# A change to a kernel

A Trainium2 kernel in raw Bass. Each change is traced through the code before it is run; then its result is given, and at the end why.

## The inputs

From the reference program:

~~~python
kernel_name = 'mk_perceiver_d1_seqx_r8_b7f3fa'
~~~

The reference program's inputs, by name, type and shape:

~~~text
x: float32 [16, 64, 128]
ctx_1024: float32 [16, 1601, 128]
L0_xattn_Wq: float32 [128, 128]
L0_xattn_bq: float32 [128]
L0_xattn_Wk: float32 [128, 128]
L0_xattn_bk: float32 [128]
L0_xattn_Wv: float32 [128, 128]
L0_xattn_bv: float32 [128]
L0_xattn_Wo: float32 [128, 128]
L0_xattn_bo: float32 [128]
L0_attn_ln1_w: float32 [128]
L0_attn_ln1_b: float32 [128]
L0_attn_ln2_w: float32 [128]
L0_attn_ln2_b: float32 [128]
L0_attn_in_proj_w: float32 [644, 128]
L0_attn_conv_w: float32 [384, 4]
L0_attn_conv_b: float32 [384]
L0_attn_dt_bias: float32 [4]
L0_attn_A_log: float32 [4]
L0_attn_D_param: float32 [4]
L0_attn_norm_w: float32 [256]
L0_attn_out_proj_w: float32 [128, 256]
L0_attn_fc_w: float32 [512, 128]
L0_attn_fc_b: float32 [512]
L0_attn_proj_w: float32 [128, 512]
L0_attn_proj_b: float32 [128]
L0_ffn_centroid: float32 [8, 128]
L0_ffn_Wg: float32 [8, 128, 342]
L0_ffn_bg: float32 [8, 342]
L0_ffn_W1: float32 [8, 128, 342]
L0_ffn_b1: float32 [8, 342]
L0_ffn_W2: float32 [8, 342, 128]
L0_ffn_b2: float32 [8, 128]
~~~

## The kernel

This version passes the check below. Parts that the changes do not touch are left out, as marked.

~~~python
from contextlib import ExitStack
import concourse.bass as bass
from concourse import mybir
ALU = mybir.AluOpType
ACT = mybir.ActivationFunctionType
AX = mybir.AxisListType
F32 = mybir.dt.float32
BF16 = mybir.dt.bfloat16
P = 128
B, LQ, LK = 16, 64, 1601
H, HD = 16, 8
T = B * LQ
NT = T // P
EPS = 1e-5
G = 4
GH = H // G
PAIR = 2 * HD
TERM = 3 * PAIR
HALVES = (0, 64)
NK = (LK + P - 1) // P
CH = 401
LKP = NK * P
LKS = 1632
VW, VH = GH * HD + 2, GH - 1
NPROB, NSCORE, NSLOT, NQ = 4, 3, 3, 4
PREFETCH = 3
LEAD = 5
M_LOW, M_SIGN, M_FIRST = 2, 3, 4
V_STEPS, K_STEPS = (2, 5), (6, 8)
H_STEP, L_STEP, C_STEPS = 1, 3, (8, 9, 11, 12)
TAIL = 10
NSPARE = 4
V_BK, V_BQ, V_LN1W, V_LN1B, V_LN2W, V_LN2B = 0, 1, 5, 6, 7, 8
V_CW, V_CB, V_D, V_NW, V_FCB = 9, 21, 24, 26, 28
V_BQL = 32
NV = 36
R_BV, R_BO, R_PB, R_ALOG, R_DTB = 0, 128, 256, 384, 388
NR = 392
MH = 4
E, NH, HT = 8, 3, 114
DT_LAST = 15
def keys_of(k):
    return min(P, LK - k * P)
def units_at(i, k):
    found = []
    for b in (i + 1, i + 2):
        lead = {1: 0, 2: 3}.get(b, LEAD)
        found += [(b, u) for u in range(16) if 1 <= b < B and
# ... lines 49 to 56 stand in the diff
    at = NK * (i - B + 2) + k - TAIL
    found = [("w", p, 0) for p in range(3) if at == 5 * p + 5]
    found += [("s", p, at - 5 * p) for p in range(3) if at in (5 * p, 5 * p + 1)]
    return found + [("o", p, 0) for p in range(3) if at == 5 * p + 4]
TOKENS = (0, P, 512, T)
# ... lines 62 to 68 stand in the diff
def ring_order():
    order = [("k", 0, 0), ("k", 0, 1), ("x", 0, 0), ("q", 0, 0)]
    order += [("m", 0, u) for u in range(16)] + [("t", 0, 0), ("v", 2, 0), ("v", 2, 1)]
    for i in range(B):
        for k in range(NK):
            order += [("m",) + unit for unit in units_at(i, k)[:1]]
            if k in V_STEPS and 0 < i < B - 2:
                order += [("v", i + 2, V_STEPS.index(k))]
            order += [("k",) + half for half in keys_at(i, k)]
            order += [("m",) + unit for unit in units_at(i, k)[1:]]
            if k == turn_step(i) and i + 1 < B:
                order += [("t", i + 1, 0)]
            order += [what for what in tail_at(i, k) if what[0] != "w" and what[2] == 0]
    return order
RING = {what: n for n, what in enumerate(ring_order())}
def by_act(what):
    kind, b, _ = what
    return kind == "x" or kind == "k" and b > 0
def emptied(what):
    n = sum(by_act(o) == by_act(what) for o in ring_order()[:RING[what] + 1])
    return by_act(what), n
EMPTIED = {what: emptied(what) for what in ring_order()}
HOLDERS = ring_order()
def spend(pe, out, lhs, rhs, times):
    for _ in range(times):
        pe.matmul(out, lhs, rhs, start=True, stop=True)
def attention(nc, A, keep):
    with ExitStack() as ctx:
        def sb(name, shape, dt=F32):
            return ctx.enter_context(nc.sbuf_tensor(name, shape, dt))
        def pb(name, shape, dt=F32):
            return ctx.enter_context(nc.psum_tensor(name, shape, dt))
        def sem(name):
            return ctx.enter_context(nc.semaphore(name))
        wq = sb("wq", [P, G, P])
        wkv = sb("wkv", [P, 2, P])
        wkv_hi = sb("wkv_hi", [P, 2, P], BF16)
        wkv_lo = sb("wkv_lo", [P, 2, P], BF16)
        one = sb("one", [P, 1])
        nident = sb("nident", [P, P])
        bq_exp = sb("bq_exp", [P, G])
        stats = sb("stats", [P, NT, 6])
        mean_var = sb("mean_var", [P, NT, 2])
        rstd = sb("rstd", [P, NT])
        shift_x = sb("shift_x", [P, NT])
        xn = sb("xn", [P, NT, P])
        xnT = sb("xnT", [P, T])
        root_of_one = sb("root_of_one", [P, 1])
        q_terms = sb("q_terms", [P, G, T], BF16)
        ctx_in = sb("ctx_in", [P, 2, LK])
        ctx_hi = sb("ctx_hi", [P, 2, LKP], BF16)
        ctx_lo = sb("ctx_lo", [P, 2, LKP], BF16)
        k_full = sb("k_full", [P, 4 * CH])
        k_hi = sb("k_hi", [P, LKS], BF16)
        k_lo = sb("k_lo", [P, LKS], BF16)
        k_stack = sb("k_stack", [P, NSLOT, G, LKS], BF16)
        q_cur = sb("q_cur", [P, NQ, G, 2, LQ], BF16)
        values = sb("values", [P, NSLOT, NK, G * VW])
        probs = sb("probs", [P, NPROB, H * LQ])
        half_max = sb("half_max", [P, 2, 2, G, 4])
        row_max = sb("row_max", [P, 16])
        ones_in = sb("ones_in", [2 * NSLOT * G, LKS], BF16)
        shift_hi = sb("shift_hi", [16, P], BF16)
        shift = sb("shift", [16, P], BF16)
        o_tok, oT = xn[:, 0:4, :], xn[:, 4:8, :]
        sel_in = xnT[0:3 * MH, 0:MH * P]
        o_rden = sb("o_rden", [P, 2, H])
        wide = pb("wide", [P, 2, 1024])
        score = pb("score", [P, NSCORE, 512])
        sums = pb("sums", [P, 512])
        q_full = keep.sums
        s_x = sem("s_x")
        s_const = sem("s_const")
        s_wkv = sem("s_wkv")
        s_later = sem("s_later")
        s_ctx = [sem(f"s_ctx{i}") for i in range(2)]
        s_ones = sem("s_ones")
        s_one = sem("s_one")
        s_wsplit = sem("s_wsplit")
        s_init = sem("s_init")
# ... lines 149 to 160 left out
        s_spare = sem("s_spare")
        s_spare_out = sem("s_spare_out")
        s_first = sem("s_first")
        s_splithi = sem("s_splithi")
        s_split = sem("s_split")
        s_wide = sem("s_wide")
        s_by_act = sem("s_by_act")
        s_by_dve = sem("s_by_dve")
# ... lines 169 to 195 left out
        def half_free(e, what):
            n = RING[what]
# ... lines 198 to 200 left out
        def filled(e, what):
            e.wait_ge(s_wide, RING[what] + 1)
            return RING[what] % 2
# ... lines 204 to 206 left out
        def spare_made(e, what):
            e.wait_ge(s_spare, SPARE[what] + 1)
# ... lines 209 to 213 left out
        def _(sp):
# ... lines 215 to 230 left out
            def load(i, b, quarters=range(4)):
                if b == 2:
                    sp.wait_ge(s_low0, 2)
                else:
                    sp.wait_ge(s_split, b - 2)
# ... lines 236 to 244 left out
                    sp.wait_ge(s_khi0, 2)
                else:
                    sp.wait_ge(s_khi, b)
                for t in range(2):
                    if t:
                        at_step(i, H_STEP)
                    for half in HALVES:
                        at = half + PAIR * t
                        sp.dma_start(k_stack[at:at + PAIR, n, :, :], k_hi[half:half + 64, :]).then_inc(done, 16)
                at_step(i, L_STEP)
                if b == 0:
                    sp.wait_ge(s_klo0, 2)
                else:
                    sp.wait_ge(s_klo, b)
                for half in HALVES:
                    at = half + PAIR * 2
                    sp.dma_start(k_stack[at:at + PAIR, n, :, :], k_lo[half:half + 64, :]).then_inc(done, 16)
            def put_shift(b):
                sp.wait_ge(s_qcur, 2 * (b + 1))
                sp.wait_ge(s_shift, b + 1)
                for p, half in enumerate(HALVES):
                    sp.dma_start(q_cur[half + TERM:half + TERM + 2, b % NQ].rearrange("p g h q -> p (g h q)"),
                                 shift[8 * p:8 * p + 8, :]).then_inc(s_shin, 16)
            def load_experts(i, k, m, r):
                if m < 2:
                    sp.wait_ge(s_split, B - 1)
                else:
                    sp.wait_ge(s_expert, 2 * (m - 1))
                at_step(i, k)
                rows = slice(32 * r, 32 * r + 32)
                sp.dma_start(ctx_in[rows, m % 2, 0:4 * NH * HT],
                             A["wgu"][rows, 2 * m:2 * m + 2].rearrange("p e g c -> p (e g c)")).then_inc(
                    s_stage[m % 2], 16)
            for i in range(-2, B):
                if i + 2 < B:
                    stack(i, i + 2)
                if i == -2:
                    load(i, 2)
                if i == -1:
                    load(i, 3)
                if i == 0:
                    load_later()
                if 4 <= i + 5 < B:
                    load(i, i + 5, (0, 1))
                if i == B - 4:
                    sp.dma_start(sel_in, A["sel"].rearrange("k h c -> k (h c)")).then_inc(s_selin, 16)
                if i == B - 4:
                    for r in range(4):
                        load_experts(i, 4 + r, 0, r)
                    load_experts(i, 8, 1, 0)
                if i == B - 3:
                    for r in range(4):
                        load_experts(i, 4 + r, 2, r)
                    load_experts(i, 8, 3, 0)
                if 1 <= i + 1 < B:
                    put_shift(i + 1)
                if 4 <= i + 5 < B:
                    load(i, i + 5, (2, 3))
                if i == B - 4:
                    for r in range(1, 4):
                        load_experts(i, 9 + r, 1, r)
                if i == B - 3:
                    for r in range(1, 4):
                        load_experts(i, 9 + r, 3, r)
            sp.wait_ge(s_later, 7 * 16)
        @block.gpsimd
        def _(pool):
            pool.memset(one[:], 1.0).then_inc(s_one, 1)
            pool.wait_ge(s_one, 1)
            pool.wait_ge(s_wkv, 16)
            pool.tensor_tensor(wkv_hi[:], wkv[:], one[:].unsqueeze(2).to_broadcast([P, 2, P]),
                               ALU.mult).then_inc(s_wsplit, 1)
            pool.wait_ge(s_wsplit, 1)
            pool.tensor_tensor(wkv_lo[:], wkv[:], wkv_hi[:], ALU.subtract).then_inc(s_wsplit, 1)
            def split(b):
                n = b % 2
                pool.wait_ge(s_ctx[n], 16 + 64 * (b // 2))
                if b < 4:
                    if b >= 2:
                        spare_made(pool, ("v", b - 2, 3))
# ... lines 325 to 333 stand in the diff
                pool.wait_ge(s_splithi, b)
# ... lines 335 to 341 stand in the diff
                pool.wait_ge(*stacks_of(b - 1))
                pool.tensor_tensor(k_hi[:, 0:LK], k_full[:, 0:LK], one[:].to_broadcast([P, LK]),
                                   ALU.mult).then_inc(s_khi, 1)
                pool.wait_ge(s_khi, b)
                pool.tensor_tensor(k_lo[:, 0:LK], k_full[:, 0:LK], k_hi[:, 0:LK], ALU.subtract).then_inc(s_klo, 1)
            def lay_queries(b):
                if b >= NQ:
                    pool.wait_ge(s_score, 2 * NK * (b - NQ + 1))
                if b == 0:
                    is_empty(pool, ("q", 0, 0))
                if b in QUERIES_OF:
                    pool.wait_ge(s_qlow, LATE_Q.index(QUERIES_OF[b]) + 1)
                for r in range(2):
                    pool.tensor_scalar(q_cur[:, b % NQ, :, r, :], q_terms[:, :, LQ * b:LQ * b + LQ],
                                       keep.marks[:, r:r + 1], None, ALU.mult).then_inc(s_qcur, 1)
            def low_queries(what):
                _, part, g = what
                toks = slice(TOKENS[part], TOKENS[part + 1])
                spare_emptied(pool, what)
                pool.tensor_tensor(q_terms[:, g, toks], q_full[:, g, toks], q_terms[:, g, toks],
                                   ALU.subtract).then_inc(s_qlow, 1)
            pool.wait_ge(s_norm, 1)
            split(1)
            lay_queries(0)
            split_keys(1)
            lay_queries(1)
# ... lines 368 to 376 stand in the diff
                if i + 4 < B:
                    split(i + 4)
                if i + PREFETCH < B:
                    split_keys(i + PREFETCH)
                    lay_queries(i + PREFETCH)
            def split_experts(m):
                pool.wait_ge(s_stage[m % 2], 64 * (m // 2 + 1))
                got = ctx_in[:, m % 2, 0:4 * NH * HT]
                hi = keep.w_hi[:, 2 * m:2 * m + 2].rearrange("p e g c -> p (e g c)")
                lo = keep.w_lo[:, 2 * m:2 * m + 2].rearrange("p e g c -> p (e g c)")
                pool.tensor_tensor(hi, got, one[:].to_broadcast([P, 4 * NH * HT]), ALU.mult).then_inc(s_expert, 1)
                pool.wait_ge(s_expert, 2 * m + 1)
                pool.tensor_tensor(lo, got, hi, ALU.subtract).then_inc(s_expert, 1)
            split_experts(0)
            split_experts(1)
            pool.wait_ge(s_later, 7 * 16)
            pool.wait_ge(s_xn, NT)
            pool.tensor_tensor(keep.x[:], keep.x[:], keep.rows[:, R_BO:R_BO + P].unsqueeze(1).to_broadcast(
                [P, NT, P]), ALU.add).then_inc(s_xbias, 1)
            pool.tensor_tensor(keep.delta[:], keep.ident[:, 0:LQ].unsqueeze(1).to_broadcast([P, 8, LQ]),
                               keep.ident[:, LQ:P].unsqueeze(1).to_broadcast([P, 8, LQ]), ALU.add).then_inc(s_laid, 1)
            for c in range(2):
                pool.tensor_scalar(keep.skip[:, c, :], keep.ident[:], keep.vecs[:, V_D + c:V_D + c + 1], None,
                                   ALU.mult).then_inc(s_laid, 1)
            for c in range(2):
                pool.tensor_scalar(keep.wout[:, c, :], keep.wout[:, c, :], keep.vecs[:, V_NW + c:V_NW + c + 1], None,
                                   ALU.mult).then_inc(s_laid, 1)
            pool.wait_ge(s_selin, 16)
            pool.tensor_copy(keep.sel[:].rearrange("k h c -> k (h c)"), sel_in).then_inc(s_laid, 1)
            pool.tensor_copy(keep.ident_bf[:], keep.ident[:]).then_inc(s_laid, 1)
            split_experts(2)
            split_experts(3)
        @block.tensor
        def _(pe):
            def product3(out, lhs_hi, lhs_lo, rhs_hi, rhs_lo):
                pe.matmul(out, lhs_hi, rhs_hi, start=True, stop=False)
                pe.matmul(out, lhs_hi, rhs_lo, start=False, stop=False)
                return pe.matmul(out, lhs_lo, rhs_hi, start=False, stop=True)
            def fill_spare(what):
                if SPARE[what] >= NSPARE:
                    pe.wait_ge(s_spare_out, SPARE[what] - NSPARE + 1)
                return spare_bank(what)
            def turned_tokens(out, part):
                first = TOKENS[part]
                for t in range(first // P, TOKENS[part + 1] // P):
                    pe.wait_ge(s_xn, t + 1)
                    last = pe.transpose(out[:, t * P - first:t * P - first + P], xn[:, t, :], keep.ident[:])
                return last
            def first_queries():
                w = half_free(pe, ("q", 0, 0))
                is_empty(pe, ("x", 0, 0))
                for g in range(G):
                    last = pe.matmul(wide[:, w, P * g:P * g + P], wq[:, g, :], xnT[:, 0:P], start=True, stop=True)
                last.then_inc(s_wide, 1)
            def make_spare(what):
                kind, b, j = what
                out = fill_spare(what)
                if kind == "v":
                    for k in range(4 * j, min(4 * j + 4, NK)):
                        ks = slice(k * P, k * P + P)
                        at = P * (k - 4 * j)
                        last = product3(out[:, at:at + P], ctx_hi[:, b % 2, ks], ctx_lo[:, b % 2, ks],
                                        wkv_hi[:, 1, :], wkv_lo[:, 1, :])
                elif kind == "k":
                    if j == 0:
                        pe.wait_ge(s_split, b)
                    at = CH * j
                    last = product3(out[:, 0:CH], wkv_hi[:, 0, :], wkv_lo[:, 0, :],
                                    ctx_hi[:, b % 2, at:at + CH], ctx_lo[:, b % 2, at:at + CH])
                elif kind == "x":
                    last = turned_tokens(out, b)
                else:
                    toks = slice(TOKENS[b], TOKENS[b + 1])
                    spare_emptied(pe, ("x", b, 0))
                    last = pe.matmul(out[:, 0:toks.stop - toks.start], wq[:, j, :], xnT[:, toks],
                                     start=True, stop=True)
                last.then_inc(s_spare, 1)
            def keys(b, half):
                n, w = b % 2, half_free(pe, ("k", b, half))
                if b == 0:
                    pe.wait_ge(s_low0, half + 1)
                elif half == 0:
                    pe.wait_ge(s_split, b)
                for c in range(2):
                    at = CH * (2 * half + c)
                    last = product3(wide[:, w, 512 * c:512 * c + CH], wkv_hi[:, 0, :], wkv_lo[:, 0, :],
                                    ctx_hi[:, n, at:at + CH], ctx_lo[:, n, at:at + CH])
                last.then_inc(s_wide, 1)
            def vals(b, half):
                n, w = b % 2, half_free(pe, ("v", b, half))
                for k in range(7 * half, 7 + 6 * half):
                    at = P * (k - 7 * half)
                    ks = slice(k * P, k * P + P)
                    last = product3(wide[:, w, at:at + P], ctx_hi[:, n, ks], ctx_lo[:, n, ks],
                                    wkv_hi[:, 1, :], wkv_lo[:, 1, :])
                last.then_inc(s_wide, 1)
            def maxima(b, u):
                g, part = u // 4, u % 4
                n, w = b % NSLOT, half_free(pe, ("m", b, u))
                if u == 0:
                    pe.wait_ge(*stacks_of(b))
                    pe.wait_ge(s_qcur, 2 * (b + 1))
                at = min(CH * part, LK - CH)
                for p, half in enumerate(HALVES):
                    last = pe.matmul(wide[:, w, 512 * p:512 * p + CH],
                                     q_cur[half:half + TERM, b % NQ, g].rearrange("p h q -> p (h q)"),
                                     k_stack[half:half + TERM, n, g, at:at + CH], start=True, stop=True)
                last.then_inc(s_wide, 1)
            def turn_max(b):
                w = half_free(pe, ("t", b, 0))
                pe.wait_ge(s_rowmax, 2 * (b + 1))
                pe.matmul(wide[0:16, w, 0:P], row_max[:, :], nident[:], start=True, stop=True).then_inc(s_wide, 1)
            def turn_sums(p, t):
                w = RING["s", p, 0] % 2
                if t == 0:
                    half_free(pe, ("s", p, 0))
                    pe.wait_ge(s_sums, 4 * p + 4)
                for j in range(GH):
                    at = P * (GH * t + j)
                    last = pe.transpose(wide[:, w, at:at + P],
                                        keep.sums[:, j, P * (2 * p + t):P * (2 * p + t) + P], keep.ident[:])
                if t == 1:
                    last.then_inc(s_wide, 1)
            def turn_tokens(p):
                w = half_free(pe, ("o", p, 0))
                pe.wait_ge(s_otok, p + 1)
                for t in range(2):
                    last = pe.transpose(wide[:, w, P * t:P * t + P], o_tok[:, 2 * (p % 2) + t, :], keep.ident[:])
                last.then_inc(s_wide, 1)
            def project_tokens(p):
                w = RING["o", p, 0] % 2
                pe.wait_ge(s_oturned, p + 1)
                if p == 0:
                    pe.wait_ge(s_later, 7 * 16)
                for t in range(2):
                    last = pe.matmul(wide[:, w, 512 + P * t:512 + P * t + P], oT[:, 2 * (p % 2) + t, :], keep.wo[:],
                                     start=True, stop=True)
                last.then_inc(s_att, 1)
            def scores(b, k):
                n, m, step = b % NSLOT, keys_of(k), NK * b + k
                if k == 0:
                    pe.wait_ge(s_shin, 32 * (b + 1))
                    if b == 0:
                        pe.wait_ge(s_ones, 32)
                if step == 0:
                    pe.wait_ge(s_spare_out, len(SPARE))
                if 2 * step + 1 >= NSCORE:
                    pe.wait_ge(s_exp, 2 * step + 1 - NSCORE + 1)
                for g in range(G):
                    for p, half in enumerate(HALVES):
                        last = pe.matmul(score[0:m, (2 * step + p) % NSCORE, P * g:P * g + P],
                                         k_stack[half:half + TERM + 2, n, g, k * P:k * P + m],
                                         q_cur[half:half + TERM + 2, b % NQ, g].rearrange("p h q -> p (h q)"),
                                         start=True, stop=True)
                        if g == G - 1:
                            last.then_inc(s_score, 1)
            def sum_values(b, k):
                n, m, slot = b % NSLOT, keys_of(k), (NK * b + k) % NPROB
                if k == 0:
                    if b < 2:
                        spare_emptied(pe, ("v", b, 3))
                    else:
                        is_empty(pe, ("v", b, 1))
                    if b:
                        pe.wait_ge(s_sums, b)
                pe.wait_ge(s_exp, 2 * (NK * b + k) + 2)
                for c, (first, heads) in enumerate(((0, VH), (VH, 1))):
                    for g in range(G):
                        q = (GH * g + first) * LQ
                        last = pe.matmul(sums[32 * g:32 * g + 32, first * LQ:(first + heads) * LQ],
                                         values[0:m, n, k, VW * g + 2 * c:VW * g + 2 * c + 32],
                                         probs[0:m, slot, q:q + heads * LQ],
                                         start=(k == 0 and c == 0), stop=(k == NK - 1), skip_group_check=True)
                last.then_inc(s_pv, 1)
            pe.wait_ge(s_wsplit, 2)
            pe.wait_ge(s_init, 3)
            keys(0, 0)
            keys(0, 1)
            pe.wait_ge(s_ident, 16)
            w = half_free(pe, ("x", 0, 0))
            turned_tokens(wide[:, w, :], 0).then_inc(s_wide, 1)
            pe.wait_ge(s_wq, 16)
            first_queries()
            for what in SPARE_FIRST:
                make_spare(what)
            for u in range(16):
# ... lines 563 to 570 stand in the diff
                vals(2, half)
            for i in range(B):
                for k in range(NK):
                    scores(i, k)
                    units = units_at(i, k)
                    if units:
                        maxima(*units[0])
                    if i >= 1 and k < 2:
                        sum_values(i - 1, NK - 2 + k)
                    if k == 3:
                        sum_values(i, 0)
                    if k >= 3:
                        sum_values(i, k - 2)
                    if k in V_STEPS and 0 < i < B - 2:
                        vals(i + 2, V_STEPS.index(k))
                    for half in keys_at(i, k):
                        keys(*half)
                    for unit in units[1:]:
                        maxima(*unit)
                    if k == turn_step(i) and i + 1 < B:
                        turn_max(i + 1)
                    for kind, p, t in tail_at(i, k):
                        if kind == "s":
                            turn_sums(p, t)
                        elif kind == "o":
                            turn_tokens(p)
                        else:
                            project_tokens(p)
            sum_values(B - 1, NK - 2)
            sum_values(B - 1, NK - 1)
            is_empty(pe, ("s", 2, 0))
            spend(pe, wide[:, RING["s", 2, 0] % 2, 0:512], ctx_hi[:, 0, 0:P], ctx_hi[:, 0, P:P + 512], 9)
        @block.scalar
        def _(act):
            for to, of in ((keep.vecs, A["vecs"]), (keep.marks, A["marks"])):
                act.dma_start(to[:], of).then_inc(s_const, 16)
            act.dma_start(keep.ident[:], A["ident"]).then_inc(s_ident, 16)
            act.dma_start(wq[:], A["wq"]).then_inc(s_wq, 16)
            act.dma_start(nident[:], A["nident"]).then_inc(s_nident, 16)
            act.wait_ge(s_one, 1)
            nc.scalar.activation(root_of_one[:], one[:], ACT.Sqrt)
            for half, there in enumerate((s_head, s_ctx[0])):
                ks = slice(2 * CH * half, min(2 * CH * half + 2 * CH, LK))
                act.wait_ge(there, 16)
                nc.scalar.copy(ctx_hi[:, 0, ks], ctx_in[:, 0, ks]).then_inc(s_first, 1)
            def first_keys(half):
                w = filled(act, ("k", 0, half))
                nc.scalar.activation(k_hi[:, 2 * CH * half:2 * CH * half + 2 * CH].rearrange("p (c k) -> p c k", c=2),
                                     wide[:, w, :].rearrange("p (c k) -> p c k", c=2)[:, :, 0:CH], ACT.Identity,
                                     bias=keep.vecs[:, V_BK:V_BK + 1]).then_inc(s_khi0, 1)
            def normalise(t):
                nc.scalar.activation(xn[:, t, :], keep.x[:, t, :], ACT.Identity, bias=shift_x[:, t:t + 1],
                                     scale=rstd[:, t:t + 1]).then_inc(s_xn, 1)
            def first_high():
                w = filled(act, ("q", 0, 0))
                for g in range(G):
                    last = nc.scalar.activation(q_terms[:, g, 0:P], wide[:, w, P * g:P * g + P], ACT.Identity,
                                                bias=keep.vecs[:, V_BQL + g:V_BQL + g + 1],
                                                scale=keep.marks[:, M_LOW:M_LOW + 1])
                last.then_inc(s_qhigh0, 1)
            def empty_spare(what):
                kind, b, j = what
                spare_made(act, what)
                src = spare_bank(what)
                if kind == "v":
                    nk = min(4, NK - 4 * j)
                    to = values[:, b % NSLOT, 4 * j:4 * j + nk, :].rearrange("p k (g c) -> p k g c", g=G)
                    for k in range(nk):
                        last = nc.scalar.copy(to[:, k, :, 1:VW - 1],
                                              src[:, P * k:P * k + P].rearrange("p (g c) -> p g c", g=G))
                elif kind == "k":
                    if j == 0 and b > 1:
                        act.wait_ge(s_klo, b - 1)
                    last = nc.scalar.activation(k_full[:, CH * j:CH * j + CH], src[:, 0:CH], ACT.Identity,
                                                bias=keep.vecs[:, V_BK:V_BK + 1])
                else:
                    toks = slice(TOKENS[b], TOKENS[b + 1])
                    got = src[:, 0:toks.stop - toks.start]
                    if kind == "x":
                        last = nc.scalar.copy(xnT[:, toks], got)
                    else:
# ... lines 652 to 654 left out
                        act.wait_ge(s_qhigh0, 2 + LATE_Q.index(what))
# ... lines 656 to 676 left out
            for what in SPARE_LATER:
# ... lines 678 to 697 left out
            for i in range(B):
# ... lines 699 to 712 left out
            sums_out(B - 1)
            nc.scalar.activation(root_of_one[:], one[:], ACT.Sqrt)
        @block.vector
        def _(dve):
# ... lines 717 to 777 left out
            def row_maxima(b):
                dve.wait_ge(s_by_dve, EMPTIED["m", b, 15][1])
                if b:
                    dve.wait_ge(s_wide, RING["t", b - 1, 0] + 1)
# ... lines 782 to 802 left out
            def divide(p):
# ... lines 804 to 809 left out
                if p >= 2:
                    dve.wait_ge(s_wide, RING["o", p - 2, 0] + 1)
# ... lines 812 to 829 left out
            def residual(p):
                w, both = RING["o", p, 0] % 2, slice(2 * p, 2 * p + 2)
# ... lines 832 to 864 left out
            for i in range(B):
                for k in range(NK):
# ... lines 867 to 871 left out
                    if k in V_STEPS and 0 < i < B - 2:
                        vals_out(i + 2, V_STEPS.index(k))
# ... lines 874 to 877 left out
                    if k == turn_step(i) and i + 1 < B:
                        shifts(i + 1)
                    for kind, p, t in tail_at(i, k):
# ... lines 881 to 883 left out
                        elif kind == "o":
# ... lines 885 to 890 left out
def mamba_mlp(nc, A, keep):
    with ExitStack() as ctx:
# ... lines 893 to 940 left out
        s = {n: sem("t_" + n) for n in names.split()}
# ... lines 942 to 976 left out
        def _(pe):
# ... lines 978 to 1023 left out
            for h in range(2):
                for c in range(2):
# ... lines 1026 to 1029 left out
                    elif h:
# ... lines 1031 to 1249 left out
        def _(dve):
# ... lines 1251 to 1256 left out
            def one_by_one(*steps):
                for ins in steps:
# ... lines 1259 to 1459 left out
def experts(nc, A, keep, out):
    with ExitStack() as ctx:
# ... lines 1462 to 1493 left out
        s = {n: sem("e_" + n) for n in names.split()}
# ... lines 1495 to 1603 left out
        def _(pool):
            pool.memset(one[:], 1.0).then_inc(s["one"], 1)
            pool.wait_ge(s["one"], 1)
            def split(e):
                got = of_expert(keep.w2, e)
                pool.tensor_tensor(of_expert(w2_hi, e), got, one[:].unsqueeze(2).to_broadcast([HT, NH, P]),
                                   ALU.mult).then_inc(s["w2s"], 1)
                pool.wait_ge(s["w2s"], e * 2 + 1)
                pool.tensor_tensor(of_expert(w2_lo, e), got, of_expert(w2_hi, e), ALU.subtract).then_inc(s["w2s"], 1)
            def low(e, h, par, prev, before):
# ... lines 1614 to 1619 left out
                if h == 1 and not isinstance(e, int):
                    split(e + 1)
            pool.sem_inc(s["lo"], 3)
            split(0)
            split(1)
            per_expert(pool, low, lambda: None, lambda step: None)
        @block.scalar
        def _(act):
# ... lines 1628 to 1639 left out
            def gates(e, h, par, prev, before):
# ... lines 1641 to 1644 left out
                for n in range(NH):
# ... lines 1646 to 1652 left out
                    elif prev:
# ... lines 1654 to 1659 left out
        def _(dve):
# ... lines 1661 to 1691 left out
            def choose(h, n):
# ... lines 1693 to 1698 left out
                elif (h, n) == (0, 2):
# ... lines 1700 to 1702 left out
                elif (h, n) == (1, 0):
# ... lines 1704 to 1708 left out
                elif (h, n) == (1, 1):
# ... lines 1710 to 1712 left out
                elif (h, n) == (1, 2):
# ... lines 1714 to 1717 left out
            def weigh_tile(e, h, t, made):
                k = 4 * h + t
                return dve.scalar_tensor_tensor(
                    out=acc[:, k, :], in0=made,
# ... lines 1722 to 1840 left out
def kernel(**inputs):
# ... lines 1842 to 1851 left out
    return np.asarray(r.results[0]["out_0"]).reshape(B, LQ, P)
~~~

## The check

Each version is built for the chip and then run in the instruction-level simulator with its race detector on. The run must end, and the outputs must be finite and agree with the reference within bounds. A version can fail by a data race, a semaphore race, a deadlock, NaN or inf, wrong values, a read of memory that it has not written, or a refusal by the build. The simulator fills memory that was never written with NaN and refuses most reads of bytes that still belong to an earlier tile.

## Change 1, to the kernel above

~~~diff
--- before.py
+++ after.py
@@ -49,8 +49,9 @@
                   NK * (b - 1) - lead + (lead + 8) * u // 16 == NK * i + k]
     return found
 def keys_at(i, k):
-    steps = K_STEPS if i else (9, 11)
-    return [(i + PREFETCH, steps.index(k))] if k in steps and i + PREFETCH < B else []
+    if i == 0:
+        return [{1: (2, 0), 3: (2, 1), 9: (3, 0), 11: (3, 1)}[k]] if k in (1, 3, 9, 11) else []
+    return [(i + PREFETCH, K_STEPS.index(k))] if k in K_STEPS and i + PREFETCH < B else []
 def turn_step(i):
     return 9 if i else 10
 def tail_at(i, k):
@@ -62,7 +63,7 @@
 SPARE_FIRST = [("v", 0, j) for j in range(4)] + [("k", 1, c) for c in range(4)] + [("x", 1, 0), ("x", 2, 0)]
 SPARE_FIRST += [("q", 1, 0), ("q", 1, 1)]
 SPARE_LATER = [("q", 1, 2), ("q", 1, 3)] + [("v", 1, 0), ("v", 1, 1), ("q", 2, 0), ("q", 2, 1), ("v", 1, 2),
-               ("v", 1, 3), ("q", 2, 2), ("q", 2, 3)] + [("k", 2, c) for c in range(4)]
+               ("v", 1, 3), ("q", 2, 2), ("q", 2, 3)]
 SPARE = {what: n for n, what in enumerate(SPARE_FIRST + SPARE_LATER)}
 QUERIES_OF = {2: ("q", 1, G - 1), 8: ("q", 2, G - 1)}
 LATE_Q = [what for what in SPARE_FIRST + SPARE_LATER if what[0] == "q"]
@@ -325,9 +326,7 @@
                     if b == 3:
                         spare_made(pool, ("k", 1, 3))
                 else:
-                    made = [RING["v", b - 2, 1]] + ([RING["k", b - 2, 1]] if b > 4 else [])
-                    if b == 4:
-                        spare_made(pool, ("k", 2, 3))
+                    made = [RING["v", b - 2, 1], RING["k", b - 2, 1]]
                     pool.wait_ge(s_wide, 1 + max(made))
                 pool.tensor_tensor(ctx_hi[:, n, 0:LK], ctx_in[:, n, :], one[:].to_broadcast([P, LK]),
                                    ALU.mult).then_inc(s_splithi, 1)
@@ -335,7 +334,7 @@
                 pool.tensor_tensor(ctx_lo[:, n, 0:LK], ctx_in[:, n, :], ctx_hi[:, n, 0:LK],
                                    ALU.subtract).then_inc(s_split, 1)
             def split_keys(b):
-                if b < PREFETCH:
+                if b == 1:
                     spare_emptied(pool, ("k", b, 3))
                 else:
                     is_empty(pool, ("k", b, 1))
@@ -368,9 +367,9 @@
             split(2)
             for what in LATE_Q[0:G]:
                 low_queries(what)
+            split(3)
+            lay_queries(2)
             split_keys(2)
-            lay_queries(2)
-            split(3)
             for what in LATE_Q[G:]:
                 low_queries(what)
             for i in range(B):
@@ -563,8 +562,6 @@
                 maxima(0, u)
                 if u < 10:
                     make_spare(SPARE_LATER[u])
-                elif u >= 12:
-                    make_spare(SPARE_LATER[u - 2])
             pe.wait_ge(s_nident, 16)
             turn_max(0)
             for half in range(2):
~~~

### Trace

1. Hunks in order.
- `keys_at`: i = 0 now gives (2,0) at k=1, (2,1) at k=3, (3,0) at k=9 and (3,1) at k=11. This alters the `wide` ring, RING and EMPTIED.
- `SPARE_LATER`: loses the four ("k",2,c) and has 10 entries. `len(SPARE)` goes from 26 to 22.
- `split`: for b >= 4, `made` always takes RING["k",b-2,1]. `spare_made(pool, ("k", 2, 3))` is gone.
- `split_keys`: b = 2 now waits on the ring (`is_empty`), not on a spare.
- Pool prologue: new order `split(3)`, `lay_queries(2)`, `split_keys(2)`, then the late `low_queries`.
- PE prologue: the `elif u >= 12` calls of `make_spare` are removed.

2. Ring consistency. `ring_order` and the PE loop both take units[:1], then values, then `keys_at`, then the remaining units. At i=0, `units_at` for b=1 has lead 0, so 8u//16 = k gives two units per step for k=0..7. The order at k=1 is m(1,2), k(2,0), m(1,3); at k=3 it is m(1,6), k(2,1), m(1,7). Two entries are added, so parity shifts only between them, and every consumer printed uses `RING[what] % 2`. The loops of the emptying engines are left out (lines 699 to 712 and 867 to 871), so their use of `keys_at` is not visible. `by_act` assigns k with b>0 to the scalar engine, which fits the order x(0), k(2,0), k(2,1), k(3,0). No fault shows.

3. Spare count. The u loop makes SPARE_LATER[0..9] for u < 10, exactly 10 entries. `scores(0,0)` waits `s_spare_out` >= 22, and 12 + 10 = 22 spares are made. The counts agree.

4. Deadlock through the pool queue? `split_keys(2)` now waits for ("k",2,1), which PE makes at i=0, k=3. Before that PE needs `s_qcur` >= 4 and `stacks_of(1)` for maxima(1,0), which come from `lay_queries(1)` and `split_keys(1)`, both earlier on pool. keys(2,0) needs `s_split` >= 2 from `split(2)`, also earlier. `split(3)` waits for ("v",1,3) and ("k",1,3), both spares made before the loop. No cycle arises up to k=3.

5. Deadlock from maxima(2,0)? For b=2 the lead is 3, so u=0 falls at 13-3 = step 10. It needs `stacks_of(2)` and `s_qcur` >= 6. `lay_queries(2)` precedes `split_keys(2)` on pool. The sync engine's `stack(0,2)` waits `s_khi` >= 2 and then `s_klo` >= 2. keys(3,0) at k=9 fills `wide`; its emptying may wait for `s_klo` >= 2, which pool reaches after k=3. This too can proceed.

6. Do the later `low_queries` on part 2 arrive too late? They cover tokens 512..1023. `q_full` is `keep.sums`, which `turn_sums` reads by token columns, so batch 8 is the first to reuse those tokens if the left-out `sums_out` writes 64 columns per batch. `lay_queries(8)` waits for `QUERIES_OF[8]`, and `lay_queries(2)` waits for ("q",1,3), index 3, hence 4 increments, made by the first four `low_queries`. The delay is harmless on the printed lines.

7. Overwriting ctx_hi slot 0 by `split(4)`: the wait is 1 + max(RING v(2,1), RING k(2,1)), and k(2,1) is the larger. `s_wide` is incremented by the last matmul of the product, and matmuls complete in program order, so both readers are finished. That direction is closed.

8. The opposite direction: who orders the reads of batch 2 after `split(2)`? The removed `make_spare(("k",2,0))` carried `if j == 0: pe.wait_ge(s_split, b)`, that is `s_split` >= 2, on the PE queue at u=12, before `vals(2, half)`. The wait must be replaced before the first read of `ctx_hi[:, 0]` and `ctx_lo[:, 0]` for b=2.

9. The first such read is now in the prologue: `for half in range(2): vals(2, half)`. `vals` begins with `n, w = b % 2, half_free(pe, ("v", b, half))` and goes straight to `product3(... ctx_hi[:, n, ks], ctx_lo[:, n, ks], ...)`. It has no `s_split` wait. keys(2,0) does wait `s_split` >= 2, but at i=0, k=1, after both `vals(2, ·)` and `scores(0,0)`. That is too late.

10. Can another PE wait imply `split(2)`? Pool order is split(1), lay_queries(0), split_keys(1), lay_queries(1), split(2). The PE waits before `vals(2,0)` are these: `s_split` >= 1 from ("k",1,0); `s_qcur` >= 2 and `stacks_of(0)` in maxima(0,0); the spare turns, whose printed emptier is the scalar engine; `s_nident`; `s_rowmax` >= 2 in `turn_max(0)`; and `half_free`. The pool signals among them precede split(2) in the pool's stream.

11. Indirect chains. `half_free(("v",2,0))` concerns the preceding holder of that half, m(0,15), and for ("v",2,1) the holder is t(0). Both are emptied on the vector side for batch 0. Lines 198 to 200 and most vector and scalar lines are left out, but `half_free` takes only a ring entry and is a ring test. The printed scalar waits for spares are on `s_klo` (only for b > 1), `s_qhigh0` and `s_spare`; none needs split(2). `low_queries` comes after split(2) but signals `s_qlow`, which no printed PE line awaits before `vals(2)`.

12. The two sides meet on real bytes. Pool writes `ctx_hi[:, n, 0:LK]` with n=0 in `split(2)` and then `ctx_lo`, while PE reads slot 0, columns 0..895 for half 0 and 896..1663 for half 1. The engines run their own streams and only semaphores order them, as the Trainium skill's architecture page ("Trainium Architecture — The Big Picture") says. `split(2)` itself waits for the load of batch 2, for ("v",0,3) and for its own passes, so it has no fixed lead over `vals(2)`. If PE wins, batch 0's terms produce batch 2's values.

13. Later batches: vals(3,0) at i=1, k=2 follows keys(3,0) at i=0, k=9, which waits `s_split` >= 3. From b=3 on, the keys still precede the values, so only batch 2 lost its order.

14. Weighing. Ring, counts and deadlock paths hold on the printed lines. The fault is the dropped `s_split` >= 2 ahead of `vals(2, half)`: an unordered write by pool and read by PE of `ctx_hi` and `ctx_lo` slot 0. It is unordered on every schedule, whatever the timing, so the race detector should report it ahead of any difference in values. The forecast is a data race; the remaining doubt is a left-out wait that happens to order it.

Verdict before the run: it fails with a data race (chance of passing: 7 in 100).

### Result

The version failed with a data race.

~~~text
RaceCondition: Single-core race (core 0)
READ(ctx_hi) without proper synchronization with prior op WRITE(ctx_hi) which is Pool instruction #17, but this READ is only synchronized with Pool instructions through #12.
Prior Instruction I-491 :  PL TensorTensor wait:S[s_spare]>=4 out=[dt.bfloat16@ctx_hi_set:[[3328, 128], [1, 1601]]] in=[dt.float32@ctx_in_set:[[3202, 128], [1, 1601]], dt.float32@one_set:[[1, 128], [0, 1601]]] op=AluOpType.mult  update:S[s_splithi]++1
Current Instruction I-938 :  PE Matmult wait:S[s_by_dve]>=19 out=[dt.float32@wide_set+1024:[[2048, 128], [1, 128]]] in=[dt.bfloat16@wkv_hi_set+128:[[256, 128], [1, 128]], dt.bfloat16@ctx_hi_set:[[3328, 128], [1, 128]]] start_tensor_calc=True stop_tensor_calc=False tile_size=(128, 128) tile_position=(0, 0) 
~~~

## Trying a fix

Steps 8 and 9 found this fault: I-938 is the first `vals(2, 0)` matmul, I-491 is `split(2)` writing `ctx_hi` as Pool #17, and PE knew Pool only through #12. The repair must restore `s_split` >= 2 before `vals(2, half)`; the prologue needs it once.

~~~diff
--- before.py
+++ after.py
@@ -565,4 +565,5 @@
             pe.wait_ge(s_nident, 16)
             turn_max(0)
+            pe.wait_ge(s_split, 2)
             for half in range(2):
                 vals(2, half)
~~~

The second `s_split` increment follows both of batch 2's splits, so the wait covers `ctx_hi` and `ctx_lo`. `split(2)` needs batch 2's load and the spare ("v", 0, 3), both available before this wait, so no cycle arises. Later values follow keys that already wait. The remaining risk is in left-out scalar lines that empty ("k", 2, half) from the ring into `k_full`, where a wait on `s_klo` is only likely; that risk is modest. Chance of passing: 87 in 100.

The patched version passed the check.

The run confirms the restored wait in the simulator; the patched version was not run on a chip. The patch cures the fault: PE again waits for both passes of `split(2)` before `vals(2, half)`, and the moved keys stay where the change put them. The forecast's `s_klo` wait in the scalar lines was a guess at left-out code, and the pass does not show those lines.

## Why change 1 failed

By the architecture skill page, engines run in parallel and only semaphores order them. In the passing kernel `make_spare(("k", 2, 0))` ran at u = 12 with `pe.wait_ge(s_split, b)`, which held the same PE queue ahead of the values. The change removed that call and its wait, and no remaining wait orders the values after `split(2)`. A chip could then read batch 0's or half-written terms; no chip run shows this.

The trace in hindsight. Steps 8 and 9 decided it. Step 10 is false in "The PE waits before `vals(2,0)` are these": printed PE lines also wait on `s_wsplit` >= 2, `s_init` >= 3, `s_low0`, `s_ident`, `s_wq` and `s_xn`. Of these the only printed Pool signal is `s_wsplit`, earlier than `split(2)`, so the conclusion stands.

Step 11 rested partly on left-out vector lines; the message settles that no hidden chain orders the pair. The ring and deadlock closures of steps 2 to 6 also leaned on left-out loops; the patched version, which keeps those edits and passed, supports them in the simulator.

To carry over. When a change removes or postpones a block on an engine's queue, list the waits inside it. Check that each later access on that queue which relied on them, here the reads of `ctx_hi` and `ctx_lo` in `vals(2, half)`, is still ordered after the work it depends on, by a wait that remains or by another chain of waits.
